# A change to a kernel

A Trainium2 kernel in raw Bass. Each change is traced through the code before it is run; then its result is given, and at the end why.

## The inputs

The reference program's inputs, by name, type and shape:

~~~text
L0_attn_x: float32 [2, 2048, 128]
L0_attn_Wdt: float32 [128, 128]
L0_attn_bdt: float32 [128]
L0_attn_WB: float32 [16, 128]
L0_attn_WC: float32 [16, 128]
L0_attn_A_log: float32 [128, 16]
L0_attn_Dp: float32 [128]
L0_ffn_router_w: float32 [64, 128]
L0_ffn_correction_bias: float32 [64]
L0_ffn_up_w: float32 [64, 128, 64]
L0_ffn_down_w: float32 [64, 64, 128]
L0_ffn_shared_up_w: float32 [128, 256]
L0_ffn_shared_down_w: float32 [256, 128]
~~~

## The kernel

This version passes the check below. Parts that the changes do not touch are left out, as marked.

~~~python
from contextlib import ExitStack
import numpy as np
import concourse.bass as bass
from concourse import mybir
F32 = mybir.dt.float32
F32R = mybir.dt.float32r
BF16 = mybir.dt.bfloat16
I32 = mybir.dt.int32
ALU = mybir.AluOpType
ACT = mybir.ActivationFunctionType
AX = mybir.AxisListType
P = 128
NORM_LIMIT = 20.0
SAFE_SQUARE = NORM_LIMIT * NORM_LIMIT * 0.99
DT_MID, DT_HALF = (0.1 + 0.001) / 2, (0.1 - 0.001) / 2
def layer_program(nc, x_in, wdt_in, bdt_in, wb_in, wc_in, alog_in, dp_in, rw_in, cbias_in,
                  up_in, down_in, sup_in, sdown_in, out):
    BATCH, SEQ, D = x_in.shape
    N = wb_in.shape[0]
    E, _, I = up_in.shape
    SH = sup_in.shape[1]
    T = BATCH * SEQ
    CT = 512
    NCH = T // CT
    CPB = SEQ // CT
    KB = CT // P
    PAIRS = E // 2
    SHP = SH // P
    SLOTS = PAIRS + SHP
    QUARTERS = 4
    G, TOPG = 8, 4
    BUFS = 4
    SBUFS = 4
    LAG = 3
    EG = E // G
    x_flat = x_in.rearrange("b l d -> (b l) d")
    out_flat = out.rearrange("b l d -> (b l) d")
    def x_chunk(c):
        return x_flat[bass.ds(c * CT, CT), :].rearrange("(k p) d -> p k d", p=P)
    def out_chunk(c):
        return out_flat[bass.ds(c * CT, CT), :].rearrange("(k p) d -> p k d", p=P)
    kept = nc.dram_tensor("rest_kept_dram", (P, T), F32).ap()
    bc_dram = nc.dram_tensor("bc_dram", (2 * N, T), F32).ap()
    gate_dram = nc.dram_tensor("gate_dram", (E, T), F32).ap()
    gate_pairs = gate_dram.rearrange("(s h) t -> h s t", h=2)
    def col(v):
        return v.rearrange("(p a) -> p a", a=1)
    with ExitStack() as ctx:
        def sb(name, shape, dt=F32):
            return ctx.enter_context(nc.sbuf_tensor(name, shape, dt))
        def sem(name):
            return ctx.enter_context(nc.semaphore(name))
# ... lines 53 to 55 left out
        sdown = sb("sdown", [P, SHP, D])
        proj_hi, proj_lo = sb("proj_hi", [P, 3, P], F32R), sb("proj_lo", [P, 3, P], F32R)
        ident = sb("ident", [P, P])
        a16 = sb("a16", [P, N])
        dtbias, dtmid = sb("dtbias", [P, 1]), sb("dtmid", [P, 1])
        bdt, dp = sb("bdt", [P, 1]), sb("dp", [P, 1])
        keep = sb("keep", [P, NCH])
        cbias = sb("cbias", [P, E])
        halves = sb("halves", [P, KB])
        dt_all, dtx_all = sb("dt_all", [P, T]), sb("dtx_all", [P, T])
        bc_all = sb("bc_all", [2 * N, T])
        x_hi, x_lo = sb("x_hi", [P, 2 * CT], F32R), sb("x_lo", [P, 2 * CT], F32R)
        rest = sb("rest", [P, 2 * CT])
# ... lines 69 to 73 left out
        zt, wexp, poly, zpos = sb("zt", [P, CT]), sb("wexp", [P, CT]), sb("poly", [P, CT]), sb("zpos", [P, CT])
# ... lines 75 to 83 left out
        wsum, wroot = sb("wsum", [P, KB]), sb("wroot", [P, KB])
        sig1, root, rootq = sb("sig1", [P, KB, E]), sb("root", [P, KB, E]), sb("rootq", [P, KB, E])
        cc = sb("cc", [P, KB, E])
        relu, act = sb("relu", [P, 2, CT]), sb("act", [P, 3, CT])
        gate_rows = sb("gate_rows", [P, SBUFS, 2, CT])
        b_rows, c_rows = sb("b_rows", [P, BUFS, CT]), sb("c_rows", [P, BUFS, CT])
        h = sb("h", [P, 2, CT])
        carry = sb("carry", [P, N])
        yacc = sb("yacc", [P, CT])
        ot, xr, res = sb("ot", [P, CT]), sb("xr", [P, KB, D]), sb("res", [P, KB, D])
        gmax = sb("gmax", [P, NCH])
        gm1, gmt, flag = sb("gm1", [P, 1]), sb("gmt", [1, 1]), sb("flag", [1, 1], I32)
        colb = sb("colb", [2 * N, 2, P])
        ones = relu[:, 0, 0:P]
        bcs, hs, da = (relu[:, 1, o:o + 2 * w].rearrange("p (b n) -> p b n", b=2)
                       for o, w in ((0, 2 * N), (128, N), (192, N)))
        junk, ss, nrm, scl = sb("junk", [P, 2, N]), sb("ss", [P, 2]), sb("nrm", [P, 2]), sb("scl", [P, 2])
        PARTS = [(0, 1, P), (1, 1, 2 * N), (2, P // E, E)]
        def proj_part(t, k, reps, width):
            return t[:, k, 0:reps * width].rearrange("p (r w) -> p r w", r=reps)
        def transposed(k, reps, width):
            start = (0, P, P + 2 * N)[k]
            return M[:, start:start + width].unsqueeze(1).broadcast_to([P, reps, width])
        QW = E * I // QUARTERS
# ... lines 108 to 113 left out
        def bank(name, banks=1):
            return ctx.enter_context(nc.psum_tensor(name, [P, banks * CT], F32))
        U = [bank("U0"), bank("U1")]
        DC = [bank("DC0"), bank("DC1")]
        DN = bank("DN", 2)
        GR = bank("GR")
        M = bank("M")
# ... lines 121 to 123 left out
        const_ready, pool_init = sem("const_ready"), sem("pool_init")
# ... lines 125 to 138 left out
        sig_log, root_ready, rootq_ready, roots_done, wsum_ready, wroot_ready = (
            sem("sig_log"), sem("root_ready"), sem("rootq_ready"), sem("roots_done"), sem("wsum_ready"), sem("wroot_ready"))
        up_done, gated_done, relu_done, sq_done, down_done = (
            sem("up_done"), sem("gated_done"), sem("relu_done"), sem("sq_done"), sem("down_done"))
        tanh_done, exp_done, db_done, scan_done = (
            sem("tanh_done"), sem("exp_done"), sem("db_done"), sem("scan_done"))
        ym_done, yacc_done, carry_done, gram_done = (
            sem("ym_done"), sem("yacc_done"), sem("carry_done"), sem("gram_done"))
        zpos_ready, rest_begun = sem("zpos_ready"), sem("rest_begun")
        dn_copied, rest_done, rest_kept, s_rest = sem("dn_copied"), sem("rest_done"), sem("rest_kept"), sem("s_rest")
        g_loaded = [sem(f"g_loaded{j}") for j in range(SBUFS)]
        b_loaded = [sem(f"b_loaded{j}") for j in range(BUFS)]
        c_loaded = [sem(f"c_loaded{j}") for j in range(BUFS)]
        ot_ready, ot_done, res_ready, diag_done, gmax_done = (
            sem("ot_ready"), sem("ot_done"), sem("res_ready"), sem("diag_done"), sem("gmax_done"))
        g_end, flag_ready = sem("g_end"), sem("flag_ready")
        ot_begun = sem("ot_begun")
        passed = sem("passed")
        s_step_dve = sem("s_step_dve")
        s_col, s_bc, s_exp, s_ss, s_norm, s_sqrt, s_ot, s_otd, s_res, s_store, s_xr = (
            sem("s_col"), sem("s_bc"), sem("s_exp"), sem("s_ss"), sem("s_norm"),
            sem("s_sqrt"), sem("s_ot"), sem("s_otd"), sem("s_res"), sem("s_store"), sem("s_xr"))
        def wait(eng, s, value):
            if not isinstance(value, int) or value > 0:
                eng.wait_ge(s, value)
        def alone(eng):
            eng.sem_inc(passed, 1)
        def act_at(slot):
            return act[:, slot % 3, :] if slot < PAIRS else (wexp[:, :] if slot == PAIRS else zt[:, :])
        def sl(c):
            return bass.ds(c * CT, CT)
        def par(c):
            return bass.ds((c % 2) * CT, CT)
        DVE_PREP = 21
        POOL_PREP = 2
        class Chain:
            def __init__(self, eng, s, base):
                self.eng, self.s, self.base, self.n = eng, s, base, 0
            def then(self, ins):
                ins.then_inc(self.s, 1)
                self.n += 1
            def wait(self, by_itself=False):
                wait(self.eng, self.s, self.base + self.n)
                if by_itself:
                    alone(self.eng)
        def wait_read(eng, c, slot):
            if slot < 0:
                c, slot = c - 1, slot + SLOTS
            if slot < PAIRS:
                wait(eng, gated_done, c * PAIRS + slot + 1)
            else:
                wait(eng, relu_done, c * SHP + slot - PAIRS + 1)
        block = ctx.enter_context(nc.Block())
        @block.sync
        def _(sp):
# ... lines 194 to 204 left out
            sp.dma_start(sdown[:, :, :], sdown_in.rearrange("(j p) h -> p j h", p=P)).then_inc(w_sdown, 16)
            def x_in_time(c, first, last):
                if not first:
                    wait(sp, stored, 16 * (c - 1))
                    alone(sp)
                    sp.dma_start(xr[:, :, :], x_chunk(c - 1)).then_inc(xr_loaded, 16)
                if not last:
                    sp.wait_ge(xn_ready, c + 1)
                    alone(sp)
                    sp.dma_start(xs[:, :, :], x_chunk(c + 1)).then_inc(x_loaded, 16)
            def store_rest(c):
                sp.wait_ge(rest_done, c + 1)
                alone(sp)
                sp.dma_start(kept[:, sl(c)], rest[:, par(c)]).then_inc(rest_kept, 16)
            def store_result(c):
                sp.wait_ge(res_ready, c + 1)
                alone(sp)
                sp.dma_start(out_chunk(c), res[:, :, :]).then_inc(stored, 16)
            def rows(c, n, first):
                j = n % BUFS
                if n == 0:
# ... lines 226 to 240 left out
            def gates_out(c):
                sp.wait_ge(gate_ready, c + 1)
                alone(sp)
                sp.dma_start(gate_dram[:, sl(c)], gate[:, :]).then_inc(gate_stored, 16)
                sp.wait_ge(gate_stored, 16 * (c + 1))
                alone(sp)
            def gates_in(c, i):
                k = c * (PAIRS // 2) + i
                j = k % SBUFS
                wait(sp, gated_done, 2 * (k - SBUFS + 1))
                for half in range(2):
                    sp.dma_start(gate_rows[half * I:(half + 1) * I, j, :, :],
                                 gate_pairs[half:half + 1, 2 * i:2 * i + 2, sl(c)].broadcast_to([I, 2, CT])
                                 ).then_inc(g_loaded[j], 16)
            def transfers(c, first, last):
                for n in range(N):
                    if n == 0:
# ... lines 258 to 279 left out
            with sp.If(safe == 0):
                with sp.Fori(0, NCH) as c:
                    sp.dma_start(rest[:, 0:CT], kept[:, sl(c)]).then_inc(s_rest, 16)
                    sp.dma_start(xr[:, :, :], x_chunk(c)).then_inc(s_xr, 16)
                    sp.wait_ge(s_res, c + 1)
# ... lines 285 to 289 left out
        def _(pool):
            g = nc.gpsimd
            n_init = [0]
            def init(ins):
                ins.then_inc(pool_init, 1)
                n_init[0] += 1
                pool.wait_ge(pool_init, n_init[0])
            init(g.memset(ident[:, :], 0.0))
            init(g.affine_select(out=ident[:, :], in_=ident[:, :], compare_op=ALU.not_equal, fill=1.0,
                                 base=0, pattern=[[-1, P]], channel_multiplier=1))
            init(g.memset(halves[:, :], -0.5))
            init(g.memset(keep[:, :], 1.0))
            for b in range(BATCH):
                init(g.memset(keep[:, b * CPB:b * CPB + 1], 0.0))
            init(g.memset(carry[:, :], 0.0))
            g.memset(gmt[:, :], 0.0).then_inc(const_ready, 1)
            def prep(pc, slot):
                chain = chains["p"]
                if slot == 1:
                    pool.wait_ge(var_ready, pc + 1)
                    alone(pool)
                    chain.then(g.tensor_scalar(vare[:, :], mv[:, :, 1], 1e-5, None, ALU.add))
                    chain.wait(True)
                    g.tensor_tensor(rstd[:, :], vare[:, :], halves[:, :], ALU.pow).then_inc(rstd_ready, 1)
                if slot == 7:
                    pool.wait_ge(xlo_ready, pc + 1)
                    pool.wait_ge(xhi_ready, pc + 1)
                    alone(pool)
                    chain.then(g.tensor_tensor(xt[:, :], x_hi[:, par(pc)].bitcast(F32),
                                               x_lo[:, par(pc)].bitcast(F32), ALU.add))
                if slot == 15:
                    pool.wait_ge(zpos_ready, pc + 1)
                    pool.wait_ge(log_done, pc + 1)
                    g.tensor_tensor(poly[:, :], poly[:, :], zpos[:, :], ALU.add).then_inc(sp_ready, 1)
                if slot == 25:
                    pool.wait_ge(wsum_ready, pc + 1)
                    g.tensor_tensor(wroot[:, :], wsum[:, :], halves[:, :], ALU.pow).then_inc(wroot_ready, 1)
                if slot == 14:
                    pool.wait_ge(sig_ready, pc + 1)
                    alone(pool)
                    g.tensor_tensor(sfc[:, :, :], sig[:, :, :], cbias[:, :].unsqueeze(1).broadcast_to([P, KB, E]),
                                    ALU.add).then_inc(sfc_ready, 1)
                if slot == 19:
                    pool.wait_ge(dt_ready, pc + 1)
                    alone(pool)
                    g.tensor_tensor(dtx_all[:, sl(pc)], dt_all[:, sl(pc)], xt[:, :], ALU.mult).then_inc(dtx_ready, 1)
                if slot == 30:
                    if not isinstance(pc, int) or pc > 1:
                        pool.wait_ge(rest_kept, 16 * (pc - 1))
                        alone(pool)
                    g.tensor_tensor(rest[:, par(pc)], xt[:, :], dp[:, 0:1].broadcast_to([P, CT]),
                                    ALU.mult).then_inc(rest_begun, 1)
            def split_up(q):
                cols = slice(q * E * I // QUARTERS, (q + 1) * E * I // QUARTERS)
                pool.wait_ge(up_high, q + 1)
                g.tensor_tensor(up_lo[:, cols], up_raw[q], up_hi[:, cols].bitcast(F32),
                                ALU.subtract).then_inc(up_split, 1)
            def out_begin(c):
                wait(pool, yacc_done, (c + 1) * (N - 1))
                pool.wait_ge(rest_begun, c + 1)
                alone(pool)
                g.tensor_tensor(ot[:, :], rest[:, par(c)], yacc[:, :], ALU.add).then_inc(ot_begun, 1)
            def out_end(c, last=False):
                pool.wait_ge(dn_copied, c + 1)
                pool.wait_ge(ot_begun, c + 1)
                alone(pool)
                if not last:
                    g.tensor_tensor(ot[:, :], ot[:, :], zt[:, :], ALU.add).then_inc(ot_ready, 1)
                g.tensor_tensor(rest[:, par(c)], rest[:, par(c)], zt[:, :], ALU.add).then_inc(rest_done, 1)
            def main(c, slot):
                if slot % 2 == 0 and 2 <= slot <= 2 * N:
                    n = slot // 2 - 1
                    pool.wait_ge(scan_done, c * N + n + 1)
                    alone(pool)
                    nxt = NCH - 1 if isinstance(c, int) and c == NCH - 1 else c + 1
                    g.tensor_tensor(carry[:, n:n + 1], h[:, n % 2, CT - 1:CT], keep[:, bass.ds(nxt, 1)],
                                    ALU.mult).then_inc(carry_done, 1)
                    if n:
                        pool.wait_ge(ym_done, c * N + n + 1)
                        wait(pool, yacc_done, c * (N - 1) + n - 1)
                        g.tensor_tensor(yacc[:, :], yacc[:, :], c_rows[:, n % BUFS, :], ALU.add).then_inc(yacc_done, 1)
            chains = {}
            def chunk(c, first, last):
                if not last:
                    chains["p"] = Chain(pool, pool_prep, (c + 1) * POOL_PREP)
                for slot in range(SLOTS):
                    if slot == 0 and not first:
                        out_begin(c - 1)
                    if first and slot in (2, 6, 10):
                        split_up(1 + (slot - 2) // 4)
                    if slot == 3 and not first:
                        out_end(c - 1)
                    main(c, slot)
                    if not last:
                        prep(c + 1, slot)
                assert last or chains["p"].n == POOL_PREP, chains["p"].n
            chains["p"] = Chain(pool, pool_prep, 0)
            for slot in range(SLOTS):
                if slot == 17:
                    pool.wait_ge(w_late, 5 * 16)
                prep(0, slot)
            chunk(0, True, False)
# ... lines 392 to 397 left out
        def _(act_e):
# ... lines 399 to 402 left out
            act_e.dma_start(dp[:, :], col(dp_in)).then_inc(w_late, 16)
            act_e.dma_start(cbias[:, :], cbias_in.rearrange("(a e) -> a e", a=1).broadcast_to([P, E])).then_inc(w_late, 16)
            def constants():
                act_e.wait_ge(w_late, 5 * 16)
                a.activation(th, alog, ACT.Tanh, scale=0.1).then_inc(act_init, 1)
                act_e.wait_ge(act_init, 1)
                a.activation(ea, th, ACT.Exp, scale=10.0).then_inc(act_init, 1)
                a.activation(sup_hi[:, :], sup_raw, ACT.Copy).then_inc(act_init, 1)
            act_e.wait_ge(wt_ready, 2)
            for part in PARTS:
                i = a.activation(proj_part(proj_hi, *part), transposed(*part), ACT.Copy)
            i.then_inc(proj_ready, 1)
            def prep(pc, slot):
                if slot == 6:
                    act_e.wait_ge(xt_done, pc + 1)
                    alone(act_e)
                    a.activation(x_hi[:, par(pc)], M[:, :], ACT.Copy).then_inc(xhi_ready, 1)
                if slot == 9:
                    act_e.wait_ge(lg_done, pc + 1)
                    a.activation(logit[:, :], M[:, :], ACT.Copy).then_inc(lg_copied, 1)
                if slot == 11:
                    act_e.wait_ge(lgt_done, pc + 1)
                    a.activation(sig[:, :, :].rearrange("p k e -> p (k e)"), M[:, 0:KB * E], ACT.Exp,
                                 scale=-1.0).then_inc(sig_exp, 1)
                    act_e.wait_ge(sig_exp, pc + 1)
                    alone(act_e)
                    a.activation(sig1[:, :, :], sig[:, :, :], ACT.Copy, bias=1.0).then_inc(sig_one, 1)
                if slot == 13:
                    act_e.wait_ge(z_done, pc + 1)
                    wait(act_e, sp_ready, pc)
                    if not isinstance(pc, int) or pc > 1:
                        act_e.wait_ge(rest_done, pc - 1)
                    a.activation(zt[:, :], M[:, :], ACT.Identity, bias=bdt[:, 0:1]).then_inc(z_copied, 1)
                    act_e.wait_ge(z_copied, pc + 1)
                    a.activation(wexp[:, :], zt[:, :], ACT.Abs).then_inc(act_prep, 1)
                    act_e.wait_ge(act_prep, 2 * pc + 1)
                    a.activation(wexp[:, :], wexp[:, :], ACT.Exp, scale=-1.0).then_inc(act_prep, 1)
                    a.activation(zpos[:, :], zt[:, :], ACT.Relu).then_inc(zpos_ready, 1)
                if slot == 14:
                    act_e.wait_ge(act_prep, 2 * pc + 2)
                    alone(act_e)
                    if not isinstance(pc, int) or pc > 1:
                        act_e.wait_ge(gmax_done, pc - 1)
                    a.activation(poly[:, :], wexp[:, :], ACT.Ln, bias=1.0).then_inc(log_done, 1)
                    act_e.wait_ge(sig_one, pc + 1)
                    a.activation(root[:, :, :], sig1[:, :, :], ACT.Ln).then_inc(sig_log, 1)
                    act_e.wait_ge(sig_log, pc + 1)
                    a.activation(root[:, :, :], root[:, :, :], ACT.Exp, scale=-0.5).then_inc(root_ready, 1)
                if slot == 15:
                    act_e.wait_ge(root_ready, pc + 1)
                    a.activation(rootq[:, :, :], root[:, :, :], ACT.Square).then_inc(rootq_ready, 1)
                if slot == 17:
                    act_e.wait_ge(roots_done, 2 * pc + 1)
                    a.activation(rootq[:, :, :], rootq[:, :, :], ACT.Copy, scale=-0.5, bias=1.5).then_inc(rootq_ready, 1)
                if slot == 16:
                    act_e.wait_ge(bc_done, pc + 1)
                    alone(act_e)
                    a.activation(bc_all[:, sl(pc)], M[0:2 * N, :], ACT.Copy).then_inc(bc_ready, 1)
                if slot == 17:
                    act_e.wait_ge(sp_ready, pc + 1)
                    a.activation(zt[:, :], poly[:, :], ACT.Tanh, scale=0.5 / DT_HALF,
                                 bias=dtbias[:, 0:1]).then_inc(th_ready, 1)
                if slot == 18:
                    act_e.wait_ge(th_ready, pc + 1)
                    alone(act_e)
                    a.activation(dt_all[:, sl(pc)], zt[:, :], ACT.Identity, scale=2.0 * DT_HALF,
                                 bias=dtmid[:, 0:1]).then_inc(dt_ready, 1)
                if slot == 27:
                    act_e.wait_ge(ct_done, pc + 1)
                    wait(act_e, gate_stored, 16 * pc)
                    a.activation(gate[:, :], M[0:E, :], ACT.Copy).then_inc(gate_ready, 1)
            def main(c, slot):
                n = slot // 2
                if n < N and slot % 2 == 0:
                    wait(act_e, scan_done, c * N + n - 1)
                    a.activation(DC[n % 2][:, :], dt_all[:, sl(c)], ACT.Tanh, scale=a16[:, n:n + 1]).then_inc(tanh_done, 1)
                if n < N and slot % 2 == 1:
                    act_e.wait_ge(tanh_done, c * N + n + 1)
                    a.activation(DC[n % 2][:, :], DC[n % 2][:, :], ACT.Exp, scale=16.0).then_inc(exp_done, 1)
                if slot:
                    square(c, slot - 1)
            def square(c, slot):
                s = c * SLOTS + slot
                if slot < PAIRS:
                    act_e.wait_ge(gated_done, c * PAIRS + slot + 1)
                else:
                    act_e.wait_ge(up_done, s + 1)
                    act_e.wait_ge(sq_done, s - 1)
                    a.activation(relu[:, slot % 2, :], U[slot % 2][:, :], ACT.Relu).then_inc(relu_done, 1)
                    act_e.wait_ge(relu_done, c * SHP + slot - PAIRS + 1)
                wait(act_e, down_done, s - LAG + 1)
                a.activation(act_at(slot), relu[:, slot % 2, :], ACT.Square).then_inc(sq_done, 1)
            def dn_copy(c):
                act_e.wait_ge(down_done, (c + 1) * SLOTS)
                a.activation(zt[:, :], DN[:, par(c)], ACT.Copy).then_inc(dn_copied, 1)
            def split_up(q):
                cols = slice(q * E * I // QUARTERS, (q + 1) * E * I // QUARTERS)
                act_e.wait_ge(w_up[q], 16)
                a.activation(up_hi[:, cols], up_raw[q], ACT.Copy).then_inc(up_high, 1)
            def chunk(c, first, last):
                for slot in range(SLOTS):
                    if slot == 3 and not first:
                        dn_copy(c - 1)
                    if slot == 0:
                        act_e.wait_ge(dt_ready, c + 1)
                        if not first:
                            square(c - 1, SLOTS - 1)
                    main(c, slot)
                    if not last:
                        prep(c + 1, slot)
# ... lines 513 to 524 left out
            square(NCH - 1, SLOTS - 1)
            act_e.wait_ge(ot_ready, NCH)
            dn_copy(NCH - 1)
            act_e.wait_ge(flag_ready, 1)
# ... lines 529 to 539 left out
        def _(dve):
# ... lines 541 to 560 left out
            def dup(t, n):
                return t.unsqueeze(2).broadcast_to([P, KB * G, n])
            RECIP_AT = {12: [0, 1], 13: [2, 3]}
            def prep(pc, slot):
                ch = chains["v"]
                def op(f, *args, **kw):
                    ch.wait(f in (v.max, v.match_replace))
                    ch.then(f(*args, **kw))
# ... lines 569 to 639 left out
                if slot in (21, 21.5):
                    ch.wait(True)
                    for k in range(KB // 2) if slot == 21 else range(KB // 2, KB):
                        i = v.max(top8[:, k, :], masked[:, k, :])
                    ch.then(i)
                if slot in (22, 22.5):
                    ch.wait(True)
                    for k in range(KB // 2) if slot == 22 else range(KB // 2, KB):
                        i = v.match_replace(out=picked[:, k, :], in_to_replace=top8[:, k, :],
# ... lines 649 to 654 left out
                if slot == 24:
                    op(v.tensor_reduce, wsum[:, :], masked[:, :, :], axis=AX.X, op=ALU.add)
                    dve.wait_ge(roots_done, 2 * pc + 2)
                    wait(dve, ct_done, pc)
                    ch.then(v.tensor_tensor(cc[:, :, :], picked[:, :, :], root[:, :, :], ALU.mult))
                if slot == 24.5:
                    ch.wait()
                    v.tensor_scalar(wsum[:, :], wsum[:, :], 1e-20, 1 / 2.5, ALU.add, ALU.mult).then_inc(wsum_ready, 1)
                if slot == 26:
                    dve.wait_ge(wroot_ready, pc + 1)
                    v.tensor_tensor(cc[:, :, :], cc[:, :, :], wroot[:, :].unsqueeze(2).broadcast_to([P, KB, E]),
                                    ALU.mult).then_inc(cc_ready, 1)
            def mul(c, slot):
                k = c * PAIRS + slot
                if slot % 2 == 0:
                    dve.wait_ge(g_loaded[k // 2 % SBUFS], 32 * (k // 2 // SBUFS + 1))
                dve.wait_ge(up_done, c * SLOTS + slot + 1)
                wait(dve, sq_done, c * SLOTS + slot - 1)
                v.scalar_tensor_tensor(out=relu[:, slot % 2, :], in0=U[slot % 2][:, :], scalar=0.0,
                                       in1=gate_rows[:, k // 2 % SBUFS, slot % 2, :],
                                       op0=ALU.max, op1=ALU.mult).then_inc(gated_done, 1)
            def ymul(c, n):
                dve.wait_ge(scan_done, c * N + n + 1)
                dve.wait_ge(c_loaded[n % BUFS], 16 * (c * (N // BUFS) + n // BUFS + 1))
                if n == 0:
                    wait(dve, ot_begun, c)
                dst = c_rows[:, n % BUFS, :] if n else yacc[:, :]
                v.tensor_tensor(dst, h[:, n % 2, :], c_rows[:, n % BUFS, :], ALU.mult).then_inc(ym_done, 1)
            diag = poly[:, :].rearrange("p (k t) -> p k t", k=KB)
            def norms(c, part):
                if part == 0:
                    dve.wait_ge(gram_done, (c + 1) * N)
                    v.tensor_tensor(diag, GR[:, :].rearrange("p (k t) -> p k t", k=KB),
                                    ident[:, :].unsqueeze(1).broadcast_to([P, KB, P]), ALU.mult).then_inc(diag_done, 1)
                else:
                    dve.wait_ge(diag_done, c + 1)
                    v.tensor_reduce(gmax[:, bass.ds(c, 1)], diag, axis=AX.XY, op=ALU.max).then_inc(gmax_done, 1)
            def result(c):
                dve.wait_ge(ot_done, c + 1)
                dve.wait_ge(xr_loaded, 16 * (c + 1))
                v.tensor_tensor(res[:, :, :], M[:, :].rearrange("p (k d) -> p k d", k=KB), xr[:, :, :],
                                ALU.add).then_inc(res_ready, 1)
            chains = {}
            def chunk(c, first, last):
                if not last:
                    chains["v"] = Chain(dve, dve_prep, (c + 1) * DVE_PREP)
                for slot in range(SLOTS):
                    n = slot // 2
                    if slot == 0:
                        dve.wait_ge(dtx_ready, c + 1)
                    if 1 <= slot <= PAIRS:
                        mul(c, slot - 1)
                    if slot % 2 == 0 and 1 <= n <= N:
                        ymul(c, n - 1)
                    if slot == 0 and not first:
                        norms(c - 1, 0)
                    if not last:
                        prep(c + 1, slot - 0.5)
                    if slot == 5 and not first:
                        result(c - 1)
                    if slot % 2 == 0 and n < N:
                        b = b_rows[:, n % BUFS, :]
                        dve.wait_ge(b_loaded[n % BUFS], 16 * (c * (N // BUFS) + n // BUFS + 1))
                        v.tensor_tensor(b, dtx_all[:, sl(c)], b, ALU.mult).then_inc(db_done, 1)
                    if slot == 9 and not first:
                        norms(c - 1, 1)
                    if slot % 2 == 1 and n < N:
                        dve.wait_ge(db_done, c * N + n + 1)
                        dve.wait_ge(exp_done, c * N + n + 1)
                        wait(dve, gram_done, c * N + n - 1)
                        wait(dve, carry_done, c * N + max(n - 1, 0))
                        initial = 0.0 if first else carry[:, n:n + 1]
                        v.tensor_tensor_scan(h[:, n % 2, :], DC[n % 2][:, :], b_rows[:, n % BUFS, :], initial,
                                             ALU.mult, ALU.add).then_inc(scan_done, 1)
                    if not last:
                        prep(c + 1, slot)
                assert last or chains["v"].n == DVE_PREP, chains["v"].n
            chains["v"] = Chain(dve, dve_prep, 0)
            for slot in range(SLOTS):
                prep(0, slot - 0.5)
                prep(0, slot)
                constants(slot)
            chunk(0, True, False)
            for c in range(1, NCH - 1):
                chunk(c, False, False)
            chunk(NCH - 1, False, True)
            norms(NCH - 1, 0)
            norms(NCH - 1, 1)
            dve.wait_ge(down_done, NCH * SLOTS)
            dve.wait_ge(ot_begun, NCH)
            v.tensor_tensor(ot[:, :], ot[:, :], DN[:, par(NCH - 1)], ALU.add).then_inc(ot_ready, 1)
            result(NCH - 1)
            dve.wait_ge(gmax_done, NCH)
            v.tensor_reduce(gm1[:, :], gmax[:, :], axis=AX.X, op=ALU.max).then_inc(g_end, 1)
            dve.wait_ge(g_end, 2)
            v.tensor_reduce(gmt[:, :], GR[0:1, 0:P], axis=AX.X, op=ALU.max).then_inc(g_end, 1)
            dve.wait_ge(g_end, 3)
            v.tensor_scalar(flag[:, :], gmt[:, :], SAFE_SQUARE, None, ALU.is_lt).then_inc(flag_ready, 1)
            dve.wait_ge(flag_ready, 1)
            safe = dve.value_load(flag[0:1, 0:1])
            with dve.If(safe == 0):
                v.memset(ones[:, :], 1.0)
                v.memset(hs[:, :, :], 0.0).then_inc(s_step_dve, 1)
                STEP = 11
                with dve.Fori(0, SEQ) as t:
                    cnt = [0]
                    def link(ins):
                        ins.then_inc(s_step_dve, 1)
                        cnt[0] += 1
                    def linked():
                        dve.wait_ge(s_step_dve, t * STEP + cnt[0] + 1)
# ... lines 766 to 807 left out
        def _(pe):
            mm = nc.tensor.matmul
            def three(dst, hi, lo, cols, start=True, stop=True):
                mm(dst, hi, x_hi[:, cols], start=start, stop=False)
                mm(dst, hi, x_lo[:, cols], start=False, stop=False)
                return mm(dst, lo, x_hi[:, cols], start=False, stop=stop)
            def transposes(src):
                for k in range(KB):
                    i = nc.tensor.transpose(M[:, k * P:(k + 1) * P], src(k), ident[:, :])
                return i
            pe.wait_ge(const_ready, 1)
            pe.wait_ge(w_small, 16 * 4)
            nc.tensor.transpose(M[:, 0:P], small[:, 0, :], ident[:, :]).then_inc(wt_ready, 1)
            rows = 2 * N + E
            nc.tensor.transpose(M[:, P:P + rows], small[0:rows, 1, :], ident[0:rows, 0:rows]).then_inc(wt_ready, 1)
            def prep(pc, slot):
                if slot == 6:
                    pe.wait_ge(xn_ready, pc + 1)
                    if not isinstance(pc, int) or pc > 1:
                        pe.wait_ge(res_ready, pc - 1)
                    transposes(lambda k: xn[:, k, :]).then_inc(xt_done, 1)
                if slot == 8:
                    pe.wait_ge(xlo_ready, pc + 1)
                    three(M[:, :], proj_hi[:, 2, :], proj_lo[:, 2, :], par(pc)).then_inc(lg_done, 1)
                if slot == 10:
                    pe.wait_ge(lg_copied, pc + 1)
                    alone(pe)
                    for k in range(KB):
                        i = nc.tensor.transpose(M[:, k * E:(k + 1) * E], logit[0:E, k * P:(k + 1) * P], ident[0:E, 0:E])
                    i.then_inc(lgt_done, 1)
                if slot == 12:
                    pe.wait_ge(sig_exp, pc + 1)
                    alone(pe)
                    three(M[:, :], proj_hi[:, 0, :], proj_lo[:, 0, :], par(pc)).then_inc(z_done, 1)
                if slot == 15:
                    pe.wait_ge(z_copied, pc + 1)
                    alone(pe)
                    three(M[0:2 * N, :], proj_hi[:, 1, 0:2 * N], proj_lo[:, 1, 0:2 * N], par(pc)).then_inc(bc_done, 1)
                if slot == 26:
                    pe.wait_ge(cc_ready, pc + 1)
                    pe.wait_ge(bc_ready, pc + 1)
                    for k in range(KB):
                        i = nc.tensor.transpose(M[0:E, k * P:(k + 1) * P], cc[:, k, :], ident[:, :])
                    i.then_inc(ct_done, 1)
            def down_mm(c, slot):
                s = c * SLOTS + slot
                pe.wait_ge(sq_done, s + 1)
                w = down[:, slot, :] if slot < PAIRS else sdown[:, slot - PAIRS, :]
                mm(DN[:, par(c)], w, act_at(slot), start=slot == 0, stop=slot == SLOTS - 1).then_inc(down_done, 1)
            def gram(c, n):
                pe.wait_ge(scan_done, c * N + n + 1)
                if n == 0:
                    wait(pe, diag_done, c)
                pe.wait_ge(ym_done, c * N + n + 1)
                top = h[:, n % 2, :].bitcast(BF16).rearrange("p (t two) -> p t two", two=2)
                for k in range(KB):
                    hb = top[:, k * P:(k + 1) * P, 1]
                    i = mm(GR[:, k * P:(k + 1) * P], hb, hb, start=n == 0 and k == 0,
                           stop=n == N - 1 and k == KB - 1, skip_group_check=True)
                i.then_inc(gram_done, 1)
            def chunk(c, first, last):
                for slot in range(SLOTS):
                    n = slot // 2
                    if slot == 0:
                        pe.wait_ge(xlo_ready, c + 1)
                    if first and slot % (PAIRS // QUARTERS) == 0 and slot < PAIRS:
                        pe.wait_ge(up_split, slot // (PAIRS // QUARTERS) + 1)
                    wait_read(pe, c, slot - 2)
                    w = slice(slot * P, (slot + 1) * P)
                    if slot < PAIRS:
                        three(U[slot % 2][:, :], up_hi[:, w], up_lo[:, w], par(c)).then_inc(up_done, 1)
                    else:
                        w = slice((slot - PAIRS) * P, (slot - PAIRS + 1) * P)
                        three(U[slot % 2][:, :], sup_hi[:, w], sup_lo[:, w], par(c)).then_inc(up_done, 1)
                    if 3 < slot:
                        if first and (slot - 3) % (PAIRS // QUARTERS) == 0 and slot - 3 < PAIRS:
                            pe.wait_ge(w_down[(slot - 3) // (PAIRS // QUARTERS)], 16)
                        down_mm(c, slot - 3)
                    elif slot < 3 and not first:
                        down_mm(c - 1, SLOTS - 3 + slot)
                    if slot % 2 == 1 and 1 <= n <= N:
                        gram(c, n - 1)
                    if slot == 3:
                        if first:
                            pe.wait_ge(w_down[0], 16)
                        down_mm(c, 0)
                    if slot == 5 and not first:
                        out_mm(c - 1)
                    if not last:
                        prep(c + 1, slot)
            def out_mm(c):
                pe.wait_ge(ot_ready, c + 1)
                if isinstance(c, int) and c == NCH - 1:
                    pe.wait_ge(res_ready, c)
                else:
                    pe.wait_ge(gate_ready, c + 2)
                transposes(lambda k: ot[:, k * P:(k + 1) * P]).then_inc(ot_done, 1)
            pe.wait_ge(proj_ready, 2)
            for slot in range(SLOTS):
                prep(0, slot)
            pe.wait_ge(dve_init, 3)
            pe.wait_ge(w_sdown, 16)
            chunk(0, True, False)
            for c in range(1, NCH - 1):
                chunk(c, False, False)
            chunk(NCH - 1, False, True)
            for slot in (3, 2, 1):
                down_mm(NCH - 1, SLOTS - slot)
            out_mm(NCH - 1)
            pe.wait_ge(g_end, 1)
            mm(GR[0:1, 0:P], gm1[:, 0:1], ident[:, :], start=True, stop=True).then_inc(g_end, 1)
            pe.wait_ge(flag_ready, 1)
            pe.wait_ge(res_ready, NCH)
            safe = pe.value_load(flag[0:1, 0:1])
            with pe.If(safe == 0):
                with pe.Fori(0, SEQ) as t:
                    pe.wait_ge(s_col, t + 1)
# ... lines 925 to 927 left out
                    pe.wait_ge(s_ss, t + 1)
                    mm(M[:, 64:66], ones[:, :], ss[:, :], start=True, stop=True).then_inc(s_norm, 1)
                with pe.Fori(0, NCH) as c:
                    pe.wait_ge(s_ot, c + 1)
                    transposes(lambda k: ot[:, k * P:(k + 1) * P]).then_inc(s_otd, 1)
_INS = ['L0_attn_x', 'L0_attn_Wdt', 'L0_attn_bdt', 'L0_attn_WB', 'L0_attn_WC', 'L0_attn_A_log', 'L0_attn_Dp',
        'L0_ffn_router_w', 'L0_ffn_correction_bias', 'L0_ffn_up_w', 'L0_ffn_down_w', 'L0_ffn_shared_up_w',
        'L0_ffn_shared_down_w']
def kernel(**inputs):
# ... lines 937 to 940 left out
    for name in _INS:
        a = np.ascontiguousarray(inputs[name])
        arrays[f"in_{name}"] = a
        args.append(nc.dram_tensor(f"in_{name}", a.shape, mybir.dt.from_np(a.dtype), kind="ExternalInput").ap())
    out = nc.dram_tensor("out_0", arrays["in_L0_attn_x"].shape, F32, kind="ExternalOutput").ap()
# ... lines 946 to 949 left out
~~~

## The check

Each version is built for the chip and then run in the instruction-level simulator with its race detector on. The run must end, and the outputs must be finite and agree with the reference within bounds. A version can fail by a data race, a semaphore race, a deadlock, NaN or inf, wrong values, a read of memory that it has not written, or a refusal by the build. The simulator fills memory that was never written with NaN and refuses most reads of bytes that still belong to an earlier tile.

## Change 1, to the kernel above

~~~diff
--- before.py
+++ after.py
@@ -59,7 +59,7 @@
         a16 = sb("a16", [P, N])
         dtbias, dtmid = sb("dtbias", [P, 1]), sb("dtmid", [P, 1])
         bdt, dp = sb("bdt", [P, 1]), sb("dp", [P, 1])
-        keep = sb("keep", [P, NCH])
+        ones_bf = sb("ones_bf", [P, 1], BF16)
         cbias = sb("cbias", [P, E])
         halves = sb("halves", [P, KB])
         dt_all, dtx_all = sb("dt_all", [P, T]), sb("dtx_all", [P, T])
@@ -87,12 +87,12 @@
         relu, act = sb("relu", [P, 2, CT]), sb("act", [P, 3, CT])
         gate_rows = sb("gate_rows", [P, SBUFS, 2, CT])
         b_rows, c_rows = sb("b_rows", [P, BUFS, CT]), sb("c_rows", [P, BUFS, CT])
-        h = sb("h", [P, 2, CT])
+        hsq = sb("hsq", [P, 2, CT], BF16)
         carry = sb("carry", [P, N])
         yacc = sb("yacc", [P, CT])
         ot, xr, res = sb("ot", [P, CT]), sb("xr", [P, KB, D]), sb("res", [P, KB, D])
-        gmax = sb("gmax", [P, NCH])
-        gm1, gmt, flag = sb("gm1", [P, 1]), sb("gmt", [1, 1]), sb("flag", [1, 1], I32)
+        gmax = sb("gmax", [1, NCH])
+        gmt, flag = sb("gmt", [1, 1]), sb("flag", [1, 1], I32)
         colb = sb("colb", [2 * N, 2, P])
         ones = relu[:, 0, 0:P]
         bcs, hs, da = (relu[:, 1, o:o + 2 * w].rearrange("p (b n) -> p b n", b=2)
@@ -142,15 +142,15 @@
             sem("up_done"), sem("gated_done"), sem("relu_done"), sem("sq_done"), sem("down_done"))
         tanh_done, exp_done, db_done, scan_done = (
             sem("tanh_done"), sem("exp_done"), sem("db_done"), sem("scan_done"))
-        ym_done, yacc_done, carry_done, gram_done = (
-            sem("ym_done"), sem("yacc_done"), sem("carry_done"), sem("gram_done"))
+        ym_done, yacc_done, carry_done, hsq_done, norm_done = (
+            sem("ym_done"), sem("yacc_done"), sem("carry_done"), sem("hsq_done"), sem("norm_done"))
         zpos_ready, rest_begun = sem("zpos_ready"), sem("rest_begun")
         dn_copied, rest_done, rest_kept, s_rest = sem("dn_copied"), sem("rest_done"), sem("rest_kept"), sem("s_rest")
         g_loaded = [sem(f"g_loaded{j}") for j in range(SBUFS)]
         b_loaded = [sem(f"b_loaded{j}") for j in range(BUFS)]
         c_loaded = [sem(f"c_loaded{j}") for j in range(BUFS)]
-        ot_ready, ot_done, res_ready, diag_done, gmax_done = (
-            sem("ot_ready"), sem("ot_done"), sem("res_ready"), sem("diag_done"), sem("gmax_done"))
+        ot_ready, ot_done, res_ready, gmax_done = (
+            sem("ot_ready"), sem("ot_done"), sem("res_ready"), sem("gmax_done"))
         g_end, flag_ready = sem("g_end"), sem("flag_ready")
         ot_begun = sem("ot_begun")
         passed = sem("passed")
@@ -181,6 +181,9 @@
                 wait(self.eng, self.s, self.base + self.n)
                 if by_itself:
                     alone(self.eng)
+        def carries(c, n):
+            full = c - c // CPB
+            return N * full + (n + 1 if (c + 1) % CPB else 0)
         def wait_read(eng, c, slot):
             if slot < 0:
                 c, slot = c - 1, slot + SLOTS
@@ -298,11 +301,7 @@
             init(g.affine_select(out=ident[:, :], in_=ident[:, :], compare_op=ALU.not_equal, fill=1.0,
                                  base=0, pattern=[[-1, P]], channel_multiplier=1))
             init(g.memset(halves[:, :], -0.5))
-            init(g.memset(keep[:, :], 1.0))
-            for b in range(BATCH):
-                init(g.memset(keep[:, b * CPB:b * CPB + 1], 0.0))
-            init(g.memset(carry[:, :], 0.0))
-            g.memset(gmt[:, :], 0.0).then_inc(const_ready, 1)
+            g.memset(ones_bf[:, :], 1.0).then_inc(const_ready, 1)
             def prep(pc, slot):
                 chain = chains["p"]
                 if slot == 1:
@@ -357,17 +356,11 @@
                     g.tensor_tensor(ot[:, :], ot[:, :], zt[:, :], ALU.add).then_inc(ot_ready, 1)
                 g.tensor_tensor(rest[:, par(c)], rest[:, par(c)], zt[:, :], ALU.add).then_inc(rest_done, 1)
             def main(c, slot):
-                if slot % 2 == 0 and 2 <= slot <= 2 * N:
-                    n = slot // 2 - 1
-                    pool.wait_ge(scan_done, c * N + n + 1)
-                    alone(pool)
-                    nxt = NCH - 1 if isinstance(c, int) and c == NCH - 1 else c + 1
-                    g.tensor_tensor(carry[:, n:n + 1], h[:, n % 2, CT - 1:CT], keep[:, bass.ds(nxt, 1)],
-                                    ALU.mult).then_inc(carry_done, 1)
-                    if n:
-                        pool.wait_ge(ym_done, c * N + n + 1)
-                        wait(pool, yacc_done, c * (N - 1) + n - 1)
-                        g.tensor_tensor(yacc[:, :], yacc[:, :], c_rows[:, n % BUFS, :], ALU.add).then_inc(yacc_done, 1)
+                n = slot // 2 - 1
+                if slot % 2 == 0 and 1 <= n < N:
+                    pool.wait_ge(ym_done, c * N + n + 1)
+                    wait(pool, yacc_done, c * (N - 1) + n - 1)
+                    g.tensor_tensor(yacc[:, :], yacc[:, :], c_rows[:, n % BUFS, :], ALU.add).then_inc(yacc_done, 1)
             chains = {}
             def chunk(c, first, last):
                 if not last:
@@ -441,8 +434,6 @@
                 if slot == 14:
                     act_e.wait_ge(act_prep, 2 * pc + 2)
                     alone(act_e)
-                    if not isinstance(pc, int) or pc > 1:
-                        act_e.wait_ge(gmax_done, pc - 1)
                     a.activation(poly[:, :], wexp[:, :], ACT.Ln, bias=1.0).then_inc(log_done, 1)
                     act_e.wait_ge(sig_one, pc + 1)
                     a.activation(root[:, :, :], sig1[:, :, :], ACT.Ln).then_inc(sig_log, 1)
@@ -474,13 +465,25 @@
             def main(c, slot):
                 n = slot // 2
                 if n < N and slot % 2 == 0:
-                    wait(act_e, scan_done, c * N + n - 1)
+                    wait(act_e, ym_done, c * N + n - 1)
+                    wait(act_e, hsq_done, c * N + n - 1)
+                    if c or n > 1:
+                        cc_, nn_ = (c, n - 2) if n > 1 else (c - 1, N + n - 2)
+                        wait(act_e, carry_done, carries(cc_, nn_))
                     a.activation(DC[n % 2][:, :], dt_all[:, sl(c)], ACT.Tanh, scale=a16[:, n:n + 1]).then_inc(tanh_done, 1)
                 if n < N and slot % 2 == 1:
                     act_e.wait_ge(tanh_done, c * N + n + 1)
                     a.activation(DC[n % 2][:, :], DC[n % 2][:, :], ACT.Exp, scale=16.0).then_inc(exp_done, 1)
                 if slot:
                     square(c, slot - 1)
+                if slot % 2 == 0 and 1 <= n <= N:
+                    state(c, n - 1)
+            def state(c, n):
+                act_e.wait_ge(scan_done, c * N + n + 1)
+                wait(act_e, norm_done, c * N + n - 1)
+                a.activation(hsq[:, n % 2, :], DC[n % 2][:, :], ACT.Square).then_inc(hsq_done, 1)
+                if (c + 1) % CPB:
+                    a.activation(carry[:, n:n + 1], DC[n % 2][:, CT - 1:CT], ACT.Copy).then_inc(carry_done, 1)
             def square(c, slot):
                 s = c * SLOTS + slot
                 if slot < PAIRS:
@@ -679,16 +682,10 @@
                 if n == 0:
                     wait(dve, ot_begun, c)
                 dst = c_rows[:, n % BUFS, :] if n else yacc[:, :]
-                v.tensor_tensor(dst, h[:, n % 2, :], c_rows[:, n % BUFS, :], ALU.mult).then_inc(ym_done, 1)
-            diag = poly[:, :].rearrange("p (k t) -> p k t", k=KB)
-            def norms(c, part):
-                if part == 0:
-                    dve.wait_ge(gram_done, (c + 1) * N)
-                    v.tensor_tensor(diag, GR[:, :].rearrange("p (k t) -> p k t", k=KB),
-                                    ident[:, :].unsqueeze(1).broadcast_to([P, KB, P]), ALU.mult).then_inc(diag_done, 1)
-                else:
-                    dve.wait_ge(diag_done, c + 1)
-                    v.tensor_reduce(gmax[:, bass.ds(c, 1)], diag, axis=AX.XY, op=ALU.max).then_inc(gmax_done, 1)
+                v.tensor_tensor(dst, DC[n % 2][:, :], c_rows[:, n % BUFS, :], ALU.mult).then_inc(ym_done, 1)
+            def norms(c):
+                dve.wait_ge(norm_done, (c + 1) * N)
+                v.tensor_reduce(gmax[:, c:c + 1], GR[0:1, :], axis=AX.X, op=ALU.max).then_inc(gmax_done, 1)
             def result(c):
                 dve.wait_ge(ot_done, c + 1)
                 dve.wait_ge(xr_loaded, 16 * (c + 1))
@@ -706,8 +703,8 @@
                         mul(c, slot - 1)
                     if slot % 2 == 0 and 1 <= n <= N:
                         ymul(c, n - 1)
-                    if slot == 0 and not first:
-                        norms(c - 1, 0)
+                    if slot == 1 and not first:
+                        norms(c - 1)
                     if not last:
                         prep(c + 1, slot - 0.5)
                     if slot == 5 and not first:
@@ -716,15 +713,14 @@
                         b = b_rows[:, n % BUFS, :]
                         dve.wait_ge(b_loaded[n % BUFS], 16 * (c * (N // BUFS) + n // BUFS + 1))
                         v.tensor_tensor(b, dtx_all[:, sl(c)], b, ALU.mult).then_inc(db_done, 1)
-                    if slot == 9 and not first:
-                        norms(c - 1, 1)
                     if slot % 2 == 1 and n < N:
                         dve.wait_ge(db_done, c * N + n + 1)
                         dve.wait_ge(exp_done, c * N + n + 1)
-                        wait(dve, gram_done, c * N + n - 1)
-                        wait(dve, carry_done, c * N + max(n - 1, 0))
-                        initial = 0.0 if first else carry[:, n:n + 1]
-                        v.tensor_tensor_scan(h[:, n % 2, :], DC[n % 2][:, :], b_rows[:, n % BUFS, :], initial,
+                        initial = 0.0
+                        if c % CPB:
+                            dve.wait_ge(carry_done, carries(c - 1, n))
+                            initial = carry[:, n:n + 1]
+                        v.tensor_tensor_scan(DC[n % 2][:, :], DC[n % 2][:, :], b_rows[:, n % BUFS, :], initial,
                                              ALU.mult, ALU.add).then_inc(scan_done, 1)
                     if not last:
                         prep(c + 1, slot)
@@ -738,17 +734,14 @@
             for c in range(1, NCH - 1):
                 chunk(c, False, False)
             chunk(NCH - 1, False, True)
-            norms(NCH - 1, 0)
-            norms(NCH - 1, 1)
+            norms(NCH - 1)
             dve.wait_ge(down_done, NCH * SLOTS)
             dve.wait_ge(ot_begun, NCH)
             v.tensor_tensor(ot[:, :], ot[:, :], DN[:, par(NCH - 1)], ALU.add).then_inc(ot_ready, 1)
             result(NCH - 1)
             dve.wait_ge(gmax_done, NCH)
-            v.tensor_reduce(gm1[:, :], gmax[:, :], axis=AX.X, op=ALU.max).then_inc(g_end, 1)
-            dve.wait_ge(g_end, 2)
-            v.tensor_reduce(gmt[:, :], GR[0:1, 0:P], axis=AX.X, op=ALU.max).then_inc(g_end, 1)
-            dve.wait_ge(g_end, 3)
+            v.tensor_reduce(gmt[:, :], gmax[:, :], axis=AX.X, op=ALU.max).then_inc(g_end, 1)
+            dve.wait_ge(g_end, 1)
             v.tensor_scalar(flag[:, :], gmt[:, :], SAFE_SQUARE, None, ALU.is_lt).then_inc(flag_ready, 1)
             dve.wait_ge(flag_ready, 1)
             safe = dve.value_load(flag[0:1, 0:1])
@@ -854,17 +847,11 @@
                 pe.wait_ge(sq_done, s + 1)
                 w = down[:, slot, :] if slot < PAIRS else sdown[:, slot - PAIRS, :]
                 mm(DN[:, par(c)], w, act_at(slot), start=slot == 0, stop=slot == SLOTS - 1).then_inc(down_done, 1)
-            def gram(c, n):
-                pe.wait_ge(scan_done, c * N + n + 1)
+            def norm(c, n):
+                pe.wait_ge(hsq_done, c * N + n + 1)
                 if n == 0:
-                    wait(pe, diag_done, c)
-                pe.wait_ge(ym_done, c * N + n + 1)
-                top = h[:, n % 2, :].bitcast(BF16).rearrange("p (t two) -> p t two", two=2)
-                for k in range(KB):
-                    hb = top[:, k * P:(k + 1) * P, 1]
-                    i = mm(GR[:, k * P:(k + 1) * P], hb, hb, start=n == 0 and k == 0,
-                           stop=n == N - 1 and k == KB - 1, skip_group_check=True)
-                i.then_inc(gram_done, 1)
+                    wait(pe, gmax_done, c)
+                mm(GR[0:1, :], ones_bf[:, :], hsq[:, n % 2, :], start=n == 0, stop=n == N - 1).then_inc(norm_done, 1)
             def chunk(c, first, last):
                 for slot in range(SLOTS):
                     n = slot // 2
@@ -886,7 +873,7 @@
                     elif slot < 3 and not first:
                         down_mm(c - 1, SLOTS - 3 + slot)
                     if slot % 2 == 1 and 1 <= n <= N:
-                        gram(c, n - 1)
+                        norm(c, n - 1)
                     if slot == 3:
                         if first:
                             pe.wait_ge(w_down[0], 16)
@@ -914,8 +901,6 @@
             for slot in (3, 2, 1):
                 down_mm(NCH - 1, SLOTS - slot)
             out_mm(NCH - 1)
-            pe.wait_ge(g_end, 1)
-            mm(GR[0:1, 0:P], gm1[:, 0:1], ident[:, :], start=True, stop=True).then_inc(g_end, 1)
             pe.wait_ge(flag_ready, 1)
             pe.wait_ge(res_ready, NCH)
             safe = pe.value_load(flag[0:1, 0:1])
~~~

### Trace

1. Hunks in order.
   - `keep` goes and `ones_bf` [P,1] BF16 comes.
   - `h` (SBUF, fp32) goes and `hsq` [P,2,512] BF16 comes. `gmax` becomes [1,NCH] and `gm1` goes.
   - `gram_done` and `diag_done` go; `hsq_done` and `norm_done` come.
   - `carries(c, n)` is new.
   - Pool init: the keep, carry and gmt memsets go, and `const_ready` moves to `ones_bf`.
   - Pool `main` loses the carry product and its `scan_done` wait.
   - ACT loses the `gmax_done` wait before `poly`. Tanh waits on `ym_done`, `hsq_done` and `carry_done`. `state` reads DC twice.
   - DVE: `ymul` reads DC, `norms` reads GR[0:1], and the scan writes DC in place.
   - PE: `norm` replaces `gram`, and the final GR matmul goes.

2. Constants. `ones_bf` is written by Pool's last init instruction, which increments `const_ready`. PE waits `const_ready` 1 before anything, and the earlier `init` calls wait for their own completion. Is `carry` read unwritten? It is read only when `c % CPB` is nonzero, after `carry_done` reaches `carries(c - 1, n)`. `gmt` is first written by the DVE reduce. Parts of constants, kernel, prep, rows and transfers are left out; nothing is assumed about them.

3. Count of carries. Take CPB=2. Chunk 0 writes N carries, chunk 1 none, chunk 2 N. `carries(0,n)` = n+1, `carries(1,n)` = N*(1-0) = N, and `carries(2,n)` = N*(2-1)+n+1. Each equals the number of increments at that point. Scan(1,n) waits n+1, which is exactly its own carry. The overwrite of `carry[:, n]` in `state(c,n)` follows `scan_done` of c*N+n+1, so the scan that read it is finished.

4. Reuse of DC by Tanh. Tanh(c,n) writes DC[n%2], whose last state is n-2. It waits `ym_done` c*N+n-1, meaning the product of n-2 has finished, and `hsq_done` at the same count. It also waits the carry copy: for n=0, (c-1,N-2); for n=1, (c-1,N-1). At c=0 with n=0 or 1 there is no predecessor. All readers are finished before the write.

5. The scan. It waits `exp_done` and `db_done`, reads DC[n%2] as its one PSUM tensor input and `b_rows` from SBUF, and writes fp32 back over the same elements. VectorE may do this: one PSUM input and a 4-byte write. Each position is read before that same position is written. Nothing on ACT touches this bank between Exp(n) and `state(c,n)`, which waits `scan_done`.

6. After `scan_done`, who reads DC[n%2]? On DVE, at slot 2n+2, `ymul` issues `v.tensor_tensor(dst, DC[n % 2][:, :], c_rows...)`. On ACT, at its slot 2n+2, `state` issues `a.activation(hsq[:, n % 2, :], DC[n % 2][:, :], ACT.Square)` and, in most chunks, the carry Copy. Both cover the same single bank, and the first two cover all 128 partitions. Does a wait separate them?
   - `ymul` waits `scan_done`, `c_loaded` and, for n=0, `ot_begun`.
   - `state` waits `scan_done` c*N+n+1 and `norm_done` c*N+n-1.

   Neither names the other's completion.

7. Could another wait order them indirectly? Take c=0, n=0, slot 2. ACT runs Tanh(1), then `square(0,1)`, which waits `gated_done` 2, then `state(0,0)`. DVE runs `mul(0,1)`, which raises `gated_done` to 2, then `ymul(0,0)` directly. So `gated_done` 2 precedes the product instead of covering it. `down_done` in `square` is for slot 1-LAG, so it is not waited. Tanh(1) waits `ym_done` 0, which is none. In the other direction, DVE's next wait on ACT is `exp_done` 2 at slot 3, after `ymul`.

   Middle trip, c=1, n=5, slot 12: Tanh(6) waits `ym_done` N+5, products up to n=4. `norm_done` N+4 covers n=3, and its `hsq` sources are no later. `gated_done` again stops at `mul(1,11)`, ahead of `ymul(1,5)`. Last trip, n=N-1: `state` waits `norm_done` c*N+N-2, again short. The pair is unordered on every trip.

8. Is a read beside a read harmless? In SBUF it was; `h` was read there by Pool, PE and DVE. PSUM differs. The Trainium skill's PSUM page says two engines on one bank and quadrant collide, "reads against reads included", with ScalarE-read against VectorE-read measured as an error and wrong reader data. The unchanged code agrees: before the last `dn_copy(NCH - 1)` ACT waits `ot_ready` NCH, the completion of DVE's read of DN, although both only read DN. DC now has no such wait. This is a bank conflict with nothing between the accesses.

9. `hsq` and GR. `state(c,n)` overwrites `hsq[n%2]` after `norm_done` c*N+n-1, so `norm(n-2)` has read it. `norm` waits `hsq_done` c*N+n+1. `norm(c,0)` with `start` waits `gmax_done` c, and `norms(c-1)` waits `norm_done` c*N. PE and DVE therefore never share GR at once. The matmul is [128,1] by [128,512], one bank, bf16 inputs, fp32 output.

10. Values. Summing squares over partitions and accumulating over N gives the same total norm per t as the former diagonal. The max goes to `gmax`, then `gmt`, then `flag`, with `g_end` 1 waited once, matching its one visible increment. Rounding of squares to bf16 touches only the guard.

11. Waits that left with removed blocks. Pool's `out_begin(c)` overwrites `ot`; does the earlier transpose still precede it? Pool now waits `ym_done` for late n; those products follow `result(c-1)` on the in-order DVE queue, which waited `ot_done` c. `poly` lost its diagonal use, so its `gmax_done` wait has no object. `yacc` still has `ot_begun` before its n=0 write.

12. Deadlock. DVE's `norms(c-1)` at slot 1 needs `norm(c-1,N-1)`, issued by PE at slot 2N+1 of the previous chunk. `state(c,n)` at ACT slot 2n+2 needs PE slot 2n-1, which needs only earlier ACT squares. Tanh(n) needs DVE slot 2n-2. No cycle appears.

13. Weighing. Counts, carries, reuse and values hold. The one fault is the simultaneous ACT and DVE read of DC[n%2], unordered from the first state of chunk 0. The remaining doubt is whether the detector treats two PSUM reads as a conflict; the explicit wait around DN suggests it does. The forecast is a PSUM bank conflict reported as a data race.

Verdict before the run: it fails with a data race (chance of passing: 27 in 100).

### Result

The version failed with a data race.

~~~text
PsumBankConflict: PSUM bank conflict (core 0): Activation READ(DC0) and the earlier DVE READ(DC0) both use PSUM bank 2, partitions 0-31, and nothing orders them: the earlier instruction is DVE instruction #77 and engine Activation is only synchronized with DVE instructions through #76.
Prior Instruction I-4687 : DVE TensorTensor wait:S[c_loaded0]>=16 out=[dt.float32@yacc_set:[[512, 128], [1, 512]]] in=[dt.float32@DC0_set:[[512, 128], [1, 512]], dt.float32@c_rows_set:[[2048, 128], [1, 512]]] op=AluOpType.mult  update:S[ym_done]++1
Current Instruction I-2120 : ACT Activation wait:S[scan_done]>=1 out=[dt.bfloat16@hsq_set:[[1024, 128], [1, 512]]] in=[dt.float32@DC0_set:[[512, 128], [1, 512]], 0, 1, 0] func=ActivationFunctionType.Square  update:S[hsq_done]++1
~~~

## Trying a fix

Steps 6 to 8 already found this fault: DVE #77 is `ymul(0,0)` reading DC0 and raising `ym_done`, while ACT's Square waits only `scan_done` 1, which reaches DVE #76. `state` has to wait for the product's own completion, `ym_done` at `c * N + n + 1`, which also covers its later carry Copy.

~~~diff
--- before.py
+++ after.py
@@ -480,5 +480,5 @@
                     state(c, n - 1)
             def state(c, n):
-                act_e.wait_ge(scan_done, c * N + n + 1)
+                act_e.wait_ge(ym_done, c * N + n + 1)
                 wait(act_e, norm_done, c * N + n - 1)
                 a.activation(hsq[:, n % 2, :], DC[n % 2][:, :], ACT.Square).then_inc(hsq_done, 1)
~~~

`ymul(c,n)` itself waits for the scan, so the new count covers both scan and product, and both ACT reads follow. The next DVE write of that bank waits `exp_done`, which comes later on ACT. The new risk is a cycle: DVE reaches `ymul` at slot 2n+2 before anything needing `state(c,n)`, and `ot_begun` for n=0 needs only the previous chunk. Left-out waits and a second hidden conflict are the remaining doubt. Chance of passing: 85 in 100.

The patched version passed the check.

The run confirms that `state` waiting on `ym_done` ends the reported conflict and builds no deadlock; the patched version was not run on a chip. It cures the fault; as ACT's queue is in order, ACT's later instructions wait for the product too. False in the try: "`scan_done` 1, which reaches DVE #76". `mul(0,1)` stands between the scan and `ymul(0,0)`; its `gated_done` 2, waited in `square(0,1)`, reaches #76.

## Why change 1 failed

In the passing kernel the state lay in SBUF `h`, and DC's only reader after Exp was the scan, so the state's readers on several engines shared no PSUM bank.

The deciding rule stands on the Trainium skill's PSUM page: two engines on one bank and quadrant conflict, reads against reads included.

A chip would likely be harmed (not run): that page reports ScalarE-read with VectorE-read raising `PSUM_COLLISION` on every execute when the streams overlapped, mostly with wrong data in the readers.

The trace in hindsight. The forecast was right, by the true cause: step 6 found the pair and step 8 supplied the rule.

Step 7 is false in "DVE's next wait on ACT is `exp_done` 2 at slot 3": `mul(0, 2)` comes earlier in that slot and waits `sq_done` 1. That wait also follows the product, so the finding stands.

Step 12 is false in "which needs only earlier ACT squares": in PE slot 2n-1, `wait_read` also waits DVE's `gated_done`.

The result settles step 13's doubt: the detector does count two PSUM reads. Step 3's CPB=2 was an example value, and step 7's slot 12 assumed PAIRS of at least 12. The trace named no second fault, and the patched version's pass shows none that the check finds.

To carry over. When a tensor with several readers moves from SBUF to PSUM, check that every two accesses by different engines to one bank and quadrant, two reads included, are ordered, directly or through other waits; sharing the producer's semaphore does not order its readers.
